# A change to a kernel

A Trainium2 kernel in raw Bass. Each change is traced through the code before it is run; then its result is given, and at the end why.

## The kernel

This version passes the check below. Parts that the changes do not touch are left out, as marked.

~~~python
from contextlib import ExitStack
import concourse.bass as bass
from concourse import mybir
ALU = mybir.AluOpType
ACT = mybir.ActivationFunctionType
F32 = mybir.dt.float32
F32R = mybir.dt.float32r
I32 = mybir.dt.int32
P = 128
BANK = 512
STEPS = 5
EPS = 1e-5
NEG_BIG = 9000000000000000.0
SLOTS = 11264
Z, R, H = 0, 1, 2
def gat_ggnn_kernel(nc, x, adj, a, in_W, in_b, out_W, out_b, r_W, r_b, z_W, z_b, h_W, h_b,
                    o1_W, o1_b, o2_W, o2_b, out):
    N, DIM = x.shape
    assert DIM == 2 * P and N % 2 == 0
    NT = -(-N // P)
    LAST = N - (NT - 1) * P
    rows = [P] * (NT - 1) + [LAST]
    FT = NT - 1
    G3 = 3 * DIM
    TPC = BANK // P
    starts = list(range(0, N, BANK))
    chunks = [(c0, min(BANK, N - c0)) for c0 in starts]
    NC = len(chunks)
    LC = NC - 1
# ... lines 30 to 33 left out
    x1_dram = nc.dram_tensor("x1_scratch", (N, DIM), F32).ap()
    ctx = ExitStack()
    with ctx:
        base = -(-nc.sbuf_base // 32) * 32
        def place(name, shape, dtype, offset):
            words = 1
            for n in shape[1:]:
                words *= n
            offset += offset % 8
            assert base + offset + 4 * words <= nc.sbuf_usable_end, (name, offset)
            return nc.alloc_sbuf_tensor_at(name, shape, dtype, offset=base + offset, align_bytes=8), \
                offset + 4 * words
        A_rows, at = place("A_rows", [P, NT, N], F32R, 0)
        cols_at = at
        A_cols, at = place("A_cols", [P, NT, N], F32R, at)
        ident_r, at = place("ident_r", [P, P], F32R, at)
        ones, at = place("ones", [P, P], F32R, at)
        beta, at = place("beta", [P, 2, 6], F32, at)
        gate_b, at = place("gate_b", [P, 6], F32, at)
        arena = at
        W_hi, at = place("W_hi", [P, 6, G3], F32R, arena)
        W_lo, at = place("W_lo", [P, 6, G3], F32R, at)
        nodes_at = at
        S_hi, lo_at = place("S_hi", [P, NT, DIM], F32R, nodes_at)
        S_lo, at = place("S_lo", [P, NT, DIM], F32R, lo_at)
        ST, at = place("ST", [P, 2, N], F32, at)
        uv_at = at
        UV_hi, at = place("UV_hi", [P, 4, BANK], F32R, at)
        UV_lo, at = place("UV_lo", [P, 4, BANK], F32R, at)
        SC_hi, at = place("SC_hi", [P, 2, BANK], F32R, at)
        SC_lo, at = place("SC_lo", [P, 2, BANK], F32R, at)
        tmp, at = place("tmp", [P, BANK], F32, at)
        degree_at = at
        DEG, at = place("DEG", [P, 2, N], F32, at)
        scores, at = place("scores", [P, 2, N], F32, arena)
        leaky, at = place("leaky", [P, 1, N], F32, at)
        b_row, at = place("b_row", [P, N], F32, at)
        centred, at = place("centred", [P, NT, DIM], F32, at)
        assert at <= nodes_at
        PT, at = place("PT", [P, 2, NT, P], F32, nodes_at)
        h, at = place("h", [P, NT, DIM], F32, lo_at)
        product, at = place("product", [P, NT, DIM], F32, nodes_at)
        W_f32, at = place("W_f32", [P, 6, G3], F32, uv_at)
        X, at = place("X", [P, NT, DIM], F32, at)
        assert at <= degree_at + 4 * N
        at = uv_at - 4 * chunks[LC][1]
        stats, at = place("stats", [P, NT, 6], F32, at)
        mean_var, at = place("mean_var", [P, NT, 2], F32, at)
        std, at = place("std", [P, NT], F32, at)
        neg_mean, at = place("neg_mean", [P, NT], F32, at)
        rstd, at = place("rstd", [P, NT], F32, at)
        newton, at = place("newton", [P, NT], F32, at)
        a_col, at = place("a_col", [P, NT], F32, at)
        b_col, at = place("b_col", [P, NT], F32, at)
        row_max, at = place("row_max", [P, NT], F32, at)
        neg_max, at = place("neg_max", [P, NT], F32, at)
        row_sum, at = place("row_sum", [P, NT], F32, at)
        warm, at = place("warm", [P, 2], F32, at)
        inv_sum, at = place("inv_sum", [P, NT], F32, at)
        assert at <= uv_at
        gate_nat, at = place("gate_nat", [P, 3, 2, G3], F32, cols_at)
        gate_T, at = place("gate_T", [P, 4, G3], F32, at)
        msg_nat, at = place("msg_nat", [P, 2, 2, DIM], F32, at)
        msg_bias, at = place("msg_bias", [P, 2, DIM], F32, at)
        bias_product, at = place("bias_product", [P, 12, DIM], F32, at)
        a_bc, at = place("a_bc", [P, 2, DIM], F32, at)
        assert at <= 2 * cols_at
        o_nat, at = place("o_nat", [P, 2, 2, DIM], F32, 0)
        o_T, at = place("o_T", [P, 2, 2, DIM], F32, at)
        o1_bias, at = place("o1_bias", [P, 2], F32, at)
        o2_bias, at = place("o2_bias", [P, DIM], F32, at)
        x1_back, at = place("x1_back", [P, NT, DIM], F32, at)
        result, at = place("result", [P, NT, DIM], F32, at)
        assert at <= cols_at
        YT, at = place("YT", [P, 2, N], F32, cols_at)
        def f32(ap):
            return ap.bitcast(F32)
        ident = f32(ident_r[:, :])
        uvp = ctx.enter_context(nc.psum_tensor("uvp", [P, 4, BANK], F32))
        gp = ctx.enter_context(nc.psum_tensor("gp", [P, 4, BANK], F32))
        def sem(name):
            return ctx.enter_context(nc.semaphore(name))
        a_in, msg_in, bias_in, gate_b_in = sem("a_in"), sem("msg_in"), sem("bias_in"), sem("gate_b_in")
        x_in = [sem(f"x_in{q}") for q in range(NC)]
        gate_in = [sem(f"gate_in{g}") for g in range(3)]
# ... lines 119 to 121 left out
        var_ready, std_ready = sem("var_ready"), sem("std_ready")
        mean_ready, centred_ready = sem("mean_ready"), sem("centred_ready")
        b_ready, b_full, b_copied, a_ready = sem("b_ready"), sem("b_full"), sem("b_copied"), sem("a_ready")
        wt_full, wt_copied = sem("wt_full"), sem("wt_copied")
        fused_full, fused_copied = sem("fused_full"), sem("fused_copied")
        beta_ready, h_ready = sem("beta_ready"), sem("h_ready")
        at_full, at_copied = sem("at_full"), sem("at_copied")
        leaky_ready, score_ready, prob_ready = sem("leaky_ready"), sem("score_ready"), sem("prob_ready")
        pt_full, pt_copied = sem("pt_full"), sem("pt_copied")
        att_full, x1_ready = sem("att_full"), sem("x1_ready")
        w_hi_ready, w_ready = sem("w_hi_ready"), sem("w_ready")
        ln2_ready, ln2_T_full, st_ready = (sem(n) for n in
                                                        ("ln2_ready", "ln2_T_full", "st_ready"))
        degree_full, degree_ready = sem("degree_full"), sem("degree_ready")
# ... lines 136 to 141 left out
        updated = sem("updated")
        t_full, t_hi, t_ready = sem("t_full"), sem("t_hi"), sem("t_ready")
        oT_full, oT_copied, y_full, y_ready = sem("oT_full"), sem("oT_copied"), sem("y_full"), sem("y_ready")
        r_out_full, x1b_ready, result_ready = sem("r_out_full"), sem("x1b_ready"), sem("result_ready")
        dve_done, loop_done = sem("dve_done"), sem("loop_done")
        pool_done = sem("pool_done")
        b_banks = [uvp[:, 2, :], uvp[:, 3, :], gp[:, 2, :]]
        y_banks = [uvp[:, 2, :], uvp[:, 3, :], uvp[:, 0, :], uvp[:, 1, :], gp[:, 0, :], gp[:, 1, :]]
        out_banks = [gp[:, 2, :], gp[:, 3, :], uvp[:, 2, :], uvp[:, 3, :]]
        ln2_banks = [uvp[:, 0, :], uvp[:, 1, :], uvp[:, 2, :], uvp[:, 3, :], gp[:, 3, :], uvp[:, 0, :]]
        fills = [list(range(q, min(q + TPC, NT))) for q in range(0, NT, TPC)]
        NF = len(fills)
        block = ctx.enter_context(nc.Block())
        @block.sync
        def _(sp):
            gates = ((Z, z_W, z_b), (R, r_W, r_b), (H, h_W, h_b))
            for q in range(NC):
                t0, t1 = chunk_tiles[q][0], min(chunk_tiles[q][-1] + 1, FT)
                sp.dma_start(X[:, t0:t1, :],
                             x[t0 * P:t1 * P, :].rearrange("(t p) d -> p t d", p=P)).then_inc(x_in[q], 16)
                if q == 0:
                    sp.dma_start(a_bc[:, :, :].rearrange("p k d -> p (k d)"),
                                 a.rearrange("k o -> o k").to_broadcast([P, 2 * DIM])).then_inc(a_in, 16)
                if q == LC:
                    sp.dma_start(X[0:LAST, FT, :], x[FT * P:N, :]).then_inc(x_in[LC], 16)
                g, w, _ = gates[q]
                sp.dma_start(gate_nat[:, g, :, :], w.rearrange("(c p) k -> p c k", p=P)).then_inc(gate_in[g], 16)
            for k, w in enumerate((in_W, out_W)):
                sp.dma_start(msg_nat[:, k, :, :], w.rearrange("(c p) k -> p c k", p=P)).then_inc(msg_in, 16)
            for k, b in enumerate((in_b, out_b)):
                sp.dma_start(msg_bias[:, k, :], b.rearrange("(o m) -> o m", o=1).to_broadcast([P, DIM])).then_inc(bias_in, 16)
            with nc.allow_non_contiguous_dma(reason="256 biases, one to a partition"):
                for g, _, b in gates:
                    sp.dma_start(gate_b[:, 2 * g:2 * g + 2], b.rearrange("(c p) -> p c", p=P)).then_inc(gate_b_in, 16)
            for t in range(NT):
                sp.wait_ge(x1_ready, t + 1)
                sp.dma_start(x1_dram[t * P:t * P + rows[t], :], X[0:rows[t], t, :]).then_inc(x1_out, 16)
            sp.wait_ge(uv_full, 4 * NC * STEPS)
            for k, w in enumerate((o1_W, o2_W)):
                sp.dma_start(o_nat[:, k, :, :], w.rearrange("(c p) k -> p c k", p=P)).then_inc(o_in, 16)
            with nc.allow_non_contiguous_dma(reason="256 biases, one to a partition"):
                sp.dma_start(o1_bias[:, :], o1_b.rearrange("(c p) -> p c", p=P)).then_inc(o_in, 16)
            sp.dma_start(o2_bias[:, :], o2_b.rearrange("(o m) -> o m", o=1).to_broadcast([P, DIM])).then_inc(x1_in, 16)
            sp.dma_start(x1_back[:, 0:FT, :], x1_dram[0:FT * P, :].rearrange("(t p) d -> p t d", p=P)).then_inc(x1_in, 16)
            sp.dma_start(x1_back[0:LAST, FT, :], x1_dram[FT * P:N, :]).then_inc(x1_in, 16)
            n = 0
            for t in range(0, NT, 2):
                n += 1
                sp.wait_ge(result_ready, min(t + 2, NT))
                if t + 1 < FT:
                    sp.dma_start(out[t * P:(t + 2) * P, :].rearrange("(t p) d -> p t d", p=P),
                                 result[:, t:t + 2, :]).then_inc(result_out, 16)
                else:
                    sp.dma_start(out[t * P:t * P + rows[t], :], result[0:rows[t], t, :]).then_inc(result_out, 16)
                    if t + 1 < NT:
                        n += 1
                        sp.dma_start(out[FT * P:N, :], result[0:LAST, FT, :]).then_inc(result_out, 16)
            sp.wait_ge(result_out, 16 * n)
            sp.wait_ge(x1_out, 16 * NT)
        @block.gpsimd
        def _(pool):
            pool.memset(ident, 0.0).then_inc(pool_done, 1)
            pool.wait_ge(pool_done, 1)
            pool.affine_select(out=ident_r[:, :], in_=ident, compare_op=ALU.not_equal, fill=1.0,
                               base=0, pattern=[[-1, P]], channel_multiplier=1).then_inc(ident_ready, 1)
            pool.memset(f32(ones[:, :]), 1.0).then_inc(ident_ready, 1)
            pool.wait_ge(gate_in[H], 16)
            for t in range(NT):
                pool.dma_start(A_rows[0:rows[t], t, :], adj[t * P:t * P + rows[t], :]).then_inc(adj_in[t], 16)
        @block.scalar
        def _(act):
            act.wait_ge(ident_ready, 2)
            act.activation(warm[:, 0:1], f32(ones[:, 0:1]), ACT.Sqrt)
            for c in range(NC):
                act.wait_ge(mean_ready, c + 1)
                for t in chunk_tiles[c]:
                    act.activation(centred[0:rows[t], t, :], X[0:rows[t], t, :], ACT.Relu,
                                   bias=neg_mean[0:rows[t], t:t + 1]).then_inc(centred_ready, 1)
                if c == LC:
                    act.wait_ge(var_ready, 1)
                    act.activation(std[:, :], mean_var[:, :, 1], ACT.Sqrt).then_inc(std_ready, 1)
                g = c
                for pair in range(3):
                    f = 3 * g + pair
                    act.wait_ge(wt_full, f + 1)
                    dst = gate_T if pair < 2 else W_f32
                    kk = 2 * pair if pair < 2 else 4
                    act.activation(dst[:, kk:kk + 2, g * DIM:(g + 1) * DIM],
                                   gp[:, f % 4, :].rearrange("p (k m) -> p k m", k=2), ACT.Copy).then_inc(wt_copied, 1)
            act.activation(warm[:, 1:2], f32(ones[:, 0:1]), ACT.Exp)
            def fused(kt):
                act.wait_ge(fused_full, 2 * kt + 1)
                act.activation(W_f32[:, kt, 0:BANK], uvp[:, kt, :], ACT.Copy).then_inc(fused_copied, 1)
                act.wait_ge(fused_full, 2 * kt + 2)
                act.activation(W_f32[:, kt, BANK:G3], gp[:, kt, 0:G3 - BANK], ACT.Copy).then_inc(fused_copied, 1)
            def leaky_scores(t):
                if t >= 1:
                    act.wait_ge(score_ready, t)
                act.activation(leaky[0:rows[t], 0, :], b_row[0:rows[t], :], ACT.Identity,
                               bias=a_col[0:rows[t], t:t + 1]).then_inc(leaky_ready, 1)
            def scale_h(tiles):
                for t in tiles:
                    p = rows[t]
                    act.activation(h[0:p, t, :], centred[0:p, t, :], ACT.Identity,
                                   scale=rstd[0:p, t:t + 1]).then_inc(h_ready, 1)
            fused(0)
            for q, tiles in enumerate(fills):
                n = min(N, (tiles[-1] + 1) * P) - tiles[0] * P
                act.wait_ge(b_full, q + 1)
                act.activation(b_row[:, tiles[0] * P:tiles[0] * P + n], b_banks[q][:, 0:n], ACT.Copy).then_inc(b_copied, 1)
            act.wait_ge(b_copied, NF)
            act.wait_ge(a_ready, 1)
            leaky_scores(0)
            fused(1)
            scale_h(range(0, NT // 2))
            fused(2)
            def columns(t):
                p = rows[t]
                for q, tiles in enumerate(fills):
                    act.wait_ge(at_full, NF * t + q + 1)
                    full = [k for k in tiles if k < FT]
                    last = act.activation(A_cols[:, full[0]:full[-1] + 1, t * P:t * P + p],
                                          gp[:, q, 0:len(full) * P].rearrange("p (k i) -> p k i", i=P)[:, :, 0:p],
                                          ACT.Copy)
                    if FT in tiles:
                        last = act.activation(A_cols[0:LAST, FT, t * P:t * P + p],
                                              gp[0:LAST, q, (FT - tiles[0]) * P:(FT - tiles[0]) * P + p],
                                              ACT.Copy)
                    last.then_inc(at_copied, 1)
            for t in range(NT):
                p = rows[t]
                act.wait_ge(score_ready, t + 1)
                act.activation(scores[0:p, t % 2, :], scores[0:p, t % 2, :], ACT.Exp,
                               bias=neg_max[0:p, t:t + 1],
                               accum_out=row_sum[0:p, t:t + 1]).then_inc(prob_ready, 1)
                if t + 1 < NT:
                    leaky_scores(t + 1)
                if t == 0:
                    fused(3)
                    scale_h(range(NT // 2, NT))
                if t == 1:
                    columns(1)
                if t >= 2:
                    act.wait_ge(att_full, t - 1)
                for q, tiles in enumerate(fills):
                    act.wait_ge(pt_full, NF * t + q + 1)
                    full = [k for k in tiles if k < FT]
                    last = act.activation(PT[:, t % 2, full[0]:full[-1] + 1, 0:p],
# ... lines 290 to 295 left out
                    last.then_inc(pt_copied, 1)
                if t == 0:
                    act.wait_ge(beta_ready, 12)
                    columns(0)
                elif t + 1 < NT:
                    columns(t + 1)
            act.wait_ge(pt_full, NF * NT)
            act.wait_ge(score_ready, NT)
            for g in range(3):
                act.activation(W_hi[:, :, g * DIM:(g + 1) * DIM], W_f32[:, :, g * DIM:(g + 1) * DIM],
                               ACT.Copy).then_inc(w_hi_ready, 1)
            act.wait_ge(var_ready, 2)
            act.activation(std[:, :], mean_var[:, :, 1], ACT.Sqrt).then_inc(std_ready, 1)
            for c, (c0, n) in enumerate(chunks):
                act.wait_ge(degree_full, c + 1)
                act.activation(DEG[:, 1, c0:c0 + n], gp[:, c, 0:n], ACT.Copy).then_inc(degree_ready, 1)
            for f in range(2 * NC):
                c, m = divmod(f, 2)
                c0, n = chunks[c]
                bank = ln2_banks[f][:, 0:n]
                act.wait_ge(ln2_T_full, f + 1)
                act.activation(ST[:, m, c0:c0 + n], bank, ACT.Relu).then_inc(st_ready, 1)
            act.wait_ge(w_ready, 3)
            act.wait_ge(degree_full, 2 * NC)
            act.wait_ge(x1_out, 16 * NT)
            for c, (c0, n) in enumerate(chunks):
                act.activation(DEG[:, 0, c0:c0 + n], gp[:, c, 0:n], ACT.Copy).then_inc(degree_ready, 1)
            with act.Fori(0, STEPS) as step:
                def state_hi(k, bank, t0, count, p):
                    act.wait_ge(t_full, step * 6 + k + 1)
                    act.activation(S_hi[0:p, t0:t0 + count, :],
                                   bank[0:p, 0:count * DIM].rearrange("p (t d) -> p t d", d=DIM),
                                   ACT.Copy).then_inc(t_hi, 1)
                state_hi(0, gp[:, 2, :], late_tiles[0], len(late_tiles) - 1, P)
                state_hi(1, gp[:, 3, :], FT, 1, LAST)
                for c, (c0, n) in enumerate(chunks):
                    for b in range(4):
                        act.wait_ge(uv_full, step * 12 + 4 * c + b + 1)
                        act.activation(UV_hi[:, b, 0:n], uvp[:, b, 0:n], ACT.Copy).then_inc(uv_hi, 1)
                    for m in range(2):
                        act.wait_ge(r_sum, step * 6 + 2 * c + m + 1)
# ... lines 337 to 349 left out
            for k in range(2):
                act.wait_ge(oT_full, k + 1)
                act.activation(o_T[:, k, :, :], uvp[:, k, :].rearrange("p (c m) -> p c m", c=2),
                               ACT.Copy).then_inc(oT_copied, 1)
            for f in range(2 * NC):
                c, m = divmod(f, 2)
# ... lines 356 to 360 left out
        def _(dve):
            chain = [0]
            def then(instruction):
                chain[0] += 1
                instruction.then_inc(dve_done, 1)
                dve.wait_ge(dve_done, chain[0])
            def statistics(tiles):
                for t in tiles:
                    last = dve.bn_stats(stats[0:rows[t], t, :], X[0:rows[t], t, :])
                then(last)
                for t in tiles:
                    last = dve.bn_aggr(mean_var[0:rows[t], t, :], stats[0:rows[t], t, :])
                return last
            def deviation():
                dve.tensor_scalar(mean_var[:, :, 1], mean_var[:, :, 1], EPS, None, ALU.add).then_inc(var_ready, 1)
            def reciprocal_deviation(turn):
                dve.wait_ge(std_ready, turn)
                then(dve.reciprocal(rstd[:, :], std[:, :]))
                then(dve.tensor_tensor(newton[:, :], rstd[:, :], rstd[:, :], ALU.mult))
                then(dve.tensor_tensor(newton[:, :], newton[:, :], mean_var[:, :, 1], ALU.mult))
                then(dve.tensor_scalar(newton[:, :], newton[:, :], -0.5, 1.5, ALU.mult, ALU.add))
                then(dve.tensor_tensor(rstd[:, :], rstd[:, :], newton[:, :], ALU.mult))
            def apply_a(half, col, t):
                p = rows[t]
                return dve.tensor_tensor_reduce(product[0:p, t, :], centred[0:p, t, :], a_bc[0:p, half, :], 1.0, 0.0,
                                                ALU.mult, ALU.add, col[0:p, t:t + 1])
            def normalise(t):
                p = rows[t]
                return dve.tensor_scalar(h[0:p, t, :], X[0:p, t, :], mean_var[0:p, t, 0:1], rstd[0:p, t:t + 1],
                                         ALU.subtract, ALU.mult)
            def penalty(t):
                p = rows[t]
                s = scores[0:p, t % 2, :]
                dve.wait_ge(adj_in[t], 16)
                if t >= 2:
                    dve.wait_ge(pt_full, NF * (t - 1))
                then(dve.tensor_scalar(s, f32(A_rows[0:p, t, :]), 0.0, NEG_BIG, ALU.is_le, ALU.mult))
            def score(t):
                p = rows[t]
                s = scores[0:p, t % 2, :]
                dve.wait_ge(leaky_ready, t + 1)
                then(dve.scalar_tensor_tensor(leaky[0:p, 0, :], leaky[0:p, 0, :], 0.01, leaky[0:p, 0, :],
                                              ALU.mult, ALU.max))
                then(dve.tensor_tensor_reduce(s, leaky[0:p, 0, :], s, 1.0, -3.0e38,
                                              ALU.subtract, ALU.max, row_max[0:p, t:t + 1]))
                dve.tensor_scalar(neg_max[0:p, t:t + 1], row_max[0:p, t:t + 1], -1.0, None,
                                  ALU.mult).then_inc(score_ready, 1)
            def residual(t):
                p = rows[t]
                bank = uvp[0:p, 3, 0:DIM] if t % 2 == 0 else gp[0:p, 3, 0:DIM]
                dve.wait_ge(prob_ready, t + 1)
                then(dve.reciprocal(inv_sum[0:p, t:t + 1], row_sum[0:p, t:t + 1]))
                dve.wait_ge(att_full, t + 1)
                last = dve.scalar_tensor_tensor(X[0:p, t, :], bank, inv_sum[0:p, t:t + 1], X[0:p, t, :],
                                                ALU.mult, ALU.add)
                last.then_inc(x1_ready, 1)
                dve.wait_ge(x1_ready, t + 1)
                return statistics([t])
# ... lines 419 to 421 left out
            def apply_b(c):
                for t in chunk_tiles[c]:
                    dve.wait_ge(centred_ready, t + 1)
                    last = apply_a(1, b_col, t)
                return last
            dve.wait_ge(a_in, 16)
            for c, tiles in enumerate(chunk_tiles):
                dve.wait_ge(x_in[c], 32 if c == LC else 16)
                then(statistics(tiles))
                dve.tensor_scalar(neg_mean[:, tiles[0]:tiles[-1] + 1], mean_var[:, tiles[0]:tiles[-1] + 1, 0], -1.0,
                                  None, ALU.mult).then_inc(mean_ready, 1)
                if c == LC:
                    deviation()
                if c >= 1:
                    apply_b(c - 1)
            then(apply_b(LC))
            reciprocal_deviation(1)
            dve.tensor_tensor(b_col[:, :], b_col[:, :], rstd[:, :], ALU.mult).then_inc(b_ready, 1)
            dve.wait_ge(b_ready, 1)
            for t in range(NT):
                last = apply_a(0, a_col, t)
            then(last)
            dve.tensor_tensor(a_col[:, :], a_col[:, :], rstd[:, :], ALU.mult).then_inc(a_ready, 1)
            penalty(0)
            dve.wait_ge(bias_in, 32)
            for g in range(3):
                dve.wait_ge(gate_in[g], 16)
                if g == 1:
                    score(0)
                for k in range(2):
                    for m in range(2):
                        i = 2 * g + m
                        dve.tensor_tensor_reduce(bias_product[:, 6 * k + i, :], gate_nat[:, g, m, k * DIM:(k + 1) * DIM],
                                                 msg_bias[:, k, :], 1.0, 0.0, ALU.mult, ALU.add,
                                                 beta[:, k, i:i + 1]).then_inc(beta_ready, 1)
            for t in range(NT):
                if t + 1 < NT:
                    penalty(t + 1)
                    score(t + 1)
                if t >= 1:
                    residual(t - 1)
            then(residual(NT - 1))
            deviation()
            reciprocal_deviation(2)
            dve.wait_ge(att_full, NT)
            for t in range(NT):
                normalise(t).then_inc(ln2_ready, 1)
            early = len(early_tiles)
            dve.wait_ge(ln2_ready, early)
            then(dve.tensor_scalar(S_hi[:, 0:early, :], h[:, 0:early, :], 0.0, None, ALU.max))
            dve.wait_ge(ln2_T_full, 2 * LC)
            dve.scalar_tensor_tensor(S_lo[:, 0:early, :], h[:, 0:early, :], 0.0, f32(S_hi[:, 0:early, :]),
                                     ALU.max, ALU.subtract).then_inc(t_ready, 1)
# ... lines 475 to 483 left out
            with dve.Fori(0, STEPS) as step:
                links = [0]
                per_step = 13 * NC
                def link(instruction):
                    links[0] += 1
                    instruction.then_inc(loop_done, 1)
                    dve.wait_ge(loop_done, step * per_step + links[0])
                def split_chunk(c):
                    c0, n = chunks[c]
                    link(dve.tensor_copy(SC_hi[:, :, 0:n], ST[:, :, c0:c0 + n]))
                    dve.tensor_tensor(SC_lo[:, :, 0:n], ST[:, :, c0:c0 + n], f32(SC_hi[:, :, 0:n]),
                                      ALU.subtract).then_inc(sc_ready, 1)
                def state_lo(k, bank, t0, count, p):
                    dve.wait_ge(t_hi, step * 6 + k + 1)
                    dve.tensor_tensor(S_lo[0:p, t0:t0 + count, :],
                                      bank[0:p, 0:count * DIM].rearrange("p (t d) -> p t d", d=DIM),
                                      f32(S_hi[0:p, t0:t0 + count, :]), ALU.subtract).then_inc(t_ready, 1)
                def add_degrees(full, sums, g, b0, c):
                    c0, n = chunks[c]
                    for m in range(2):
                        bank = gp[:, b0 + m, 0:n]
                        dve.wait_ge(full, step * 6 + 2 * c + m + 1)
                        if c == 0 and g == R and m == 0:
                            dve.wait_ge(degree_ready, 2 * NC)
                        link(dve.scalar_tensor_tensor(bank, DEG[:, 1, c0:c0 + n], beta[:, 0, 2 * g + m:2 * g + m + 1],
                                                      bank, ALU.mult, ALU.add))
                        dve.scalar_tensor_tensor(bank, DEG[:, 0, c0:c0 + n], beta[:, 1, 2 * g + m:2 * g + m + 1],
                                                 bank, ALU.mult, ALU.add).then_inc(sums, 1)
                split_chunk(0)
                state_lo(0, gp[:, 2, :], late_tiles[0], len(late_tiles) - 1, P)
                state_lo(1, gp[:, 3, :], FT, 1, LAST)
                for c, (c0, n) in enumerate(chunks):
                    for b in range(4):
# ... lines 517 to 558 left out
                dve.wait_ge(r_out_full, t + 1)
                dve.tensor_tensor(result[0:p, t, :], out_banks[t % 4][0:p, 0:DIM], x1_back[0:p, t, :],
                                  ALU.add).then_inc(result_ready, 1)
        @block.tensor
        def _(pe):
            pe.wait_ge(ident_ready, 2)
            for f in range(9):
                g, pair = divmod(f, 3)
                if pair == 0:
                    pe.wait_ge(gate_in[g], 16)
                if f >= 4:
                    pe.wait_ge(wt_copied, f - 3)
                for kk in range(2):
                    for m in range(2):
                        k0 = (2 * pair + kk) * P
                        last = pe.transpose(gp[:, f % 4, kk * DIM + m * P:kk * DIM + (m + 1) * P],
                                            gate_nat[:, g, m, k0:k0 + P], ident)
                last.then_inc(wt_full, 1)
            def fuse(kt):
                k, half = divmod(kt, 2)
                for bank, c0, n in ((uvp, 0, BANK), (gp, BANK, G3 - BANK)):
                    for tt in range(2):
                        last = pe.matmul(bank[:, kt, 0:n], msg_nat[:, k, tt, half * P:(half + 1) * P],
                                         gate_T[:, 2 * k + tt, c0:c0 + n], start=(tt == 0), stop=(tt == 1))
                    last.then_inc(fused_full, 1)
            pe.wait_ge(msg_in, 32)
            pe.wait_ge(wt_copied, 9)
            fuse(0)
            pe.wait_ge(b_ready, 1)
            for q, tiles in enumerate(fills):
                for t in tiles:
                    p = rows[t]
                    last = pe.matmul(b_banks[q][:, (t - tiles[0]) * P:(t - tiles[0]) * P + p],
                                     b_col[0:p, t:t + 1].to_broadcast([p, P]), f32(ident_r[0:p, 0:p]),
                                     start=True, stop=True)
                last.then_inc(b_full, 1)
            fuse(1)
            pe.wait_ge(b_copied, NF)
            fuse(2)
            def transpose_adjacency(t):
                p = rows[t]
                pe.wait_ge(adj_in[t], 16)
                for q, tiles in enumerate(fills):
                    if t >= 1:
                        pe.wait_ge(at_copied, NF * (t - 1) + q + 1)
                    else:
                        pe.wait_ge(fused_copied, 2 * q + 2)
                    for k in tiles:
                        last = pe.transpose(gp[0:rows[k], q, (k - tiles[0]) * P:(k - tiles[0]) * P + p].bitcast(F32R),
                                            A_rows[0:p, t, k * P:k * P + rows[k]], ident_r[0:p, 0:p])
                    last.then_inc(at_full, 1)
            transpose_adjacency(0)
            fuse(3)
            pe.wait_ge(fused_copied, 8)
            for t in range(NT):
                p = rows[t]
                pe.wait_ge(prob_ready, t + 1)
                for q, tiles in enumerate(fills):
                    if t >= 1:
                        pe.wait_ge(pt_copied, NF * (t - 1) + q + 1)
                    for k in tiles:
                        last = pe.transpose(uvp[0:rows[k], q, (k - tiles[0]) * P:(k - tiles[0]) * P + p],
# ... lines 621 to 627 left out
                for k in range(NT):
                    if k % TPC == 0:
                        pe.wait_ge(pt_copied, NF * t + k // TPC + 1)
                    if t == 0:
                        pe.wait_ge(h_ready, k + 1)
                    last = pe.matmul(bank, PT[0:rows[k], t % 2, k, 0:p], h[0:rows[k], k, :],
                                     start=(k == 0), stop=(k == NT - 1))
                last.then_inc(att_full, 1)
                if t == 0:
                    transpose_adjacency(1)
            def degrees(A):
                for c, (c0, n) in enumerate(chunks):
                    if A is A_rows:
                        pe.wait_ge(degree_ready, c + 1)
                    for t in range(NT):
                        last = pe.matmul(gp[:, c, 0:n], ones[0:rows[t], :], A[0:rows[t], t, c0:c0 + n],
                                         start=(t == 0), stop=(t == NT - 1))
                    last.then_inc(degree_full, 1)
            pe.wait_ge(at_copied, NF * NT)
            degrees(A_cols)
            for f in range(2 * NC):
                c, m = divmod(f, 2)
                bank = ln2_banks[f]
                if f == 0:
                    pe.wait_ge(x1_ready, NT)
                if f == 5:
                    pe.wait_ge(st_ready, 1)
                for t in chunk_tiles[c]:
                    p = rows[t]
                    i0 = t * P - chunks[c][0]
                    pe.wait_ge(ln2_ready, t + 1)
                    last = pe.transpose(bank[:, i0:i0 + p], h[0:p, t, m * P:(m + 1) * P], f32(ident_r[0:p, 0:p]))
                last.then_inc(ln2_T_full, 1)
            degrees(A_rows)
            pe.wait_ge(st_ready, 2 * NC)
            with pe.Fori(0, STEPS) as step:
                def propagate(b, c, tiles, first, final):
                    c0, n = chunks[c]
                    m = b % 2
                    A = A_cols if b < 2 else A_rows
                    for t in tiles:
                        p = rows[t]
                        for part in (S_hi, S_lo):
                            ins = pe.matmul(uvp[:, b, 0:n], part[0:p, t, m * P:(m + 1) * P], A[0:p, t, c0:c0 + n],
                                            start=(first and t == tiles[0] and part is S_hi),
                                            stop=(final and t == tiles[-1] and part is S_lo))
                    if final:
                        ins.then_inc(uv_full, 1)
                def transpose_state(bank, tiles, column=0):
                    for i, t in enumerate(tiles):
                        p = rows[t]
                        for m in range(2):
                            ins = pe.transpose(bank[0:p, i * DIM + m * P:i * DIM + (m + 1) * P],
                                               ST[:, m, t * P:t * P + p], ident)
                    ins.then_inc(t_full, 1)
                def gate(bank, n, g, m, operands, first, final):
                    cols = slice(g * DIM + m * P, g * DIM + (m + 1) * P)
                    for i, (kt, hi, lo) in enumerate(operands):
                        for j, (w, v) in enumerate(((W_hi, hi), (W_hi, lo), (W_lo, hi))):
                            ins = pe.matmul(bank, w[:, kt, cols], v, start=(first and i == 0 and j == 0),
                                            stop=(final and i == len(operands) - 1 and j == 2))
                    return ins
# ... lines 690 to 692 left out
                pe.wait_ge(updated, step * 6 + 1)
                pe.wait_ge(degree_ready, 2 * NC)
                transpose_state(gp[:, 2, :], late_tiles[:-1])
                transpose_state(gp[:, 3, :], late_tiles[-1:])
                propagate(3, 0, early_tiles, True, False)
                pe.wait_ge(t_ready, step * 6 + 3)
                for c, (c0, n) in enumerate(chunks):
# ... lines 700 to 716 left out
                    for m in range(2):
                        gate(gp[:, m, 0:n], n, R, m, message, False, True).then_inc(r_full, 1)
                    if c == LC:
                        for k in range(4):
# ... lines 721 to 755 left out
_INS = ['x', 'adj', 'L0_gnn_a', 'L1_gnn_in_W', 'L1_gnn_in_b', 'L1_gnn_out_W', 'L1_gnn_out_b', 'L1_gnn_r_W',
        'L1_gnn_r_b', 'L1_gnn_z_W', 'L1_gnn_z_b', 'L1_gnn_h_W', 'L1_gnn_h_b', 'L1_gnn_o1_W', 'L1_gnn_o1_b',
        'L1_gnn_o2_W', 'L1_gnn_o2_b']
def kernel(**inputs):
# ... lines 760 to 765 left out
    for name in _INS:
        a = _np.ascontiguousarray(inputs[name])
        arrays[f"in_{name}_dram"] = a
        args.append(nc.dram_tensor(f"in_{name}_dram", a.shape, _mybir.dt.from_np(a.dtype), kind="ExternalInput").ap())
    args.append(nc.dram_tensor("out_0_dram", inputs['x'].shape, _mybir.dt.float32, kind="ExternalOutput").ap())
# ... lines 771 to 774 left out
~~~

## The check

Each version is built for the chip and then run in the instruction-level simulator with its race detector on. The run must end, and the outputs must be finite and agree with the reference within bounds. A version can fail by a data race, a semaphore race, a deadlock, NaN or inf, wrong values, a read of memory that it has not written, or a refusal by the build. The simulator fills memory that was never written with NaN and refuses most reads of bytes that still belong to an earlier tile.

## Change 1, to the kernel above

~~~diff
--- before.py
+++ after.py
@@ -68,6 +68,7 @@
         scores, at = place("scores", [P, 2, N], F32, arena)
         leaky, at = place("leaky", [P, 1, N], F32, at)
         b_row, at = place("b_row", [P, N], F32, at)
+        row_copy, _ = place("row_copy", [P, N], F32, at)
         centred, at = place("centred", [P, NT, DIM], F32, at)
         assert at <= nodes_at
         PT, at = place("PT", [P, 2, NT, P], F32, nodes_at)
@@ -88,6 +89,7 @@
         row_max, at = place("row_max", [P, NT], F32, at)
         neg_max, at = place("neg_max", [P, NT], F32, at)
         row_sum, at = place("row_sum", [P, NT], F32, at)
+        degree_col, at = place("degree_col", [P, NT], F32, at)
         warm, at = place("warm", [P, 2], F32, at)
         inv_sum, at = place("inv_sum", [P, NT], F32, at)
         assert at <= uv_at
@@ -125,6 +127,7 @@
         wt_full, wt_copied = sem("wt_full"), sem("wt_copied")
         fused_full, fused_copied = sem("fused_full"), sem("fused_copied")
         beta_ready, h_ready = sem("beta_ready"), sem("h_ready")
+        row_summed, row_summed_odd = sem("row_summed"), sem("row_summed_odd")
         at_full, at_copied = sem("at_full"), sem("at_copied")
         leaky_ready, score_ready, prob_ready = sem("leaky_ready"), sem("score_ready"), sem("prob_ready")
         pt_full, pt_copied = sem("pt_full"), sem("pt_copied")
@@ -145,7 +148,7 @@
         r_out_full, x1b_ready, result_ready = sem("r_out_full"), sem("x1b_ready"), sem("result_ready")
         dve_done, loop_done = sem("dve_done"), sem("loop_done")
         pool_done = sem("pool_done")
-        b_banks = [uvp[:, 2, :], uvp[:, 3, :], gp[:, 2, :]]
+        b_banks = [uvp[:, 2, :], uvp[:, 3, :], gp[:, 1, :]]
         y_banks = [uvp[:, 2, :], uvp[:, 3, :], uvp[:, 0, :], uvp[:, 1, :], gp[:, 0, :], gp[:, 1, :]]
         out_banks = [gp[:, 2, :], gp[:, 3, :], uvp[:, 2, :], uvp[:, 3, :]]
         ln2_banks = [uvp[:, 0, :], uvp[:, 1, :], uvp[:, 2, :], uvp[:, 3, :], gp[:, 3, :], uvp[:, 0, :]]
@@ -164,10 +167,10 @@
                                  a.rearrange("k o -> o k").to_broadcast([P, 2 * DIM])).then_inc(a_in, 16)
                 if q == LC:
                     sp.dma_start(X[0:LAST, FT, :], x[FT * P:N, :]).then_inc(x_in[LC], 16)
+                    for k, w in enumerate((in_W, out_W)):
+                        sp.dma_start(msg_nat[:, k, :, :], w.rearrange("(c p) k -> p c k", p=P)).then_inc(msg_in, 16)
                 g, w, _ = gates[q]
                 sp.dma_start(gate_nat[:, g, :, :], w.rearrange("(c p) k -> p c k", p=P)).then_inc(gate_in[g], 16)
-            for k, w in enumerate((in_W, out_W)):
-                sp.dma_start(msg_nat[:, k, :, :], w.rearrange("(c p) k -> p c k", p=P)).then_inc(msg_in, 16)
             for k, b in enumerate((in_b, out_b)):
                 sp.dma_start(msg_bias[:, k, :], b.rearrange("(o m) -> o m", o=1).to_broadcast([P, DIM])).then_inc(bias_in, 16)
             with nc.allow_non_contiguous_dma(reason="256 biases, one to a partition"):
@@ -212,6 +215,14 @@
         def _(act):
             act.wait_ge(ident_ready, 2)
             act.activation(warm[:, 0:1], f32(ones[:, 0:1]), ACT.Sqrt)
+            def gate_blocks(g):
+                for pair in range(3):
+                    f = 3 * g + pair
+                    act.wait_ge(wt_full, f + 1)
+                    dst = gate_T if pair < 2 else W_f32
+                    kk = 2 * pair if pair < 2 else 4
+                    act.activation(dst[:, kk:kk + 2, g * DIM:(g + 1) * DIM],
+                                   gp[:, f % 4, :].rearrange("p (k m) -> p k m", k=2), ACT.Copy).then_inc(wt_copied, 1)
             for c in range(NC):
                 act.wait_ge(mean_ready, c + 1)
                 for t in chunk_tiles[c]:
@@ -220,21 +231,19 @@
                 if c == LC:
                     act.wait_ge(var_ready, 1)
                     act.activation(std[:, :], mean_var[:, :, 1], ACT.Sqrt).then_inc(std_ready, 1)
-                g = c
-                for pair in range(3):
-                    f = 3 * g + pair
-                    act.wait_ge(wt_full, f + 1)
-                    dst = gate_T if pair < 2 else W_f32
-                    kk = 2 * pair if pair < 2 else 4
-                    act.activation(dst[:, kk:kk + 2, g * DIM:(g + 1) * DIM],
-                                   gp[:, f % 4, :].rearrange("p (k m) -> p k m", k=2), ACT.Copy).then_inc(wt_copied, 1)
+                if c < LC:
+                    gate_blocks(c)
             act.activation(warm[:, 1:2], f32(ones[:, 0:1]), ACT.Exp)
-            def fused(kt):
-                act.wait_ge(fused_full, 2 * kt + 1)
-                act.activation(W_f32[:, kt, 0:BANK], uvp[:, kt, :], ACT.Copy).then_inc(fused_copied, 1)
-                act.wait_ge(fused_full, 2 * kt + 2)
-                act.activation(W_f32[:, kt, BANK:G3], gp[:, kt, 0:G3 - BANK], ACT.Copy).then_inc(fused_copied, 1)
+            def fused(f):
+                act.wait_ge(fused_full, f + 1)
+                if f < 4:
+                    act.activation(W_f32[:, f, 0:BANK], uvp[:, f, :], ACT.Copy).then_inc(fused_copied, 1)
+                else:
+                    act.activation(W_f32[:, f - 4, BANK:G3], gp[:, f - 4, 0:G3 - BANK],
+                                   ACT.Copy).then_inc(fused_copied, 1)
             def leaky_scores(t):
+                if t == 1:
+                    act.wait_ge(a_ready, 2)
                 if t >= 1:
                     act.wait_ge(score_ready, t)
                 act.activation(leaky[0:rows[t], 0, :], b_row[0:rows[t], :], ACT.Identity,
@@ -245,6 +254,7 @@
                     act.activation(h[0:p, t, :], centred[0:p, t, :], ACT.Identity,
                                    scale=rstd[0:p, t:t + 1]).then_inc(h_ready, 1)
             fused(0)
+            fused(1)
             for q, tiles in enumerate(fills):
                 n = min(N, (tiles[-1] + 1) * P) - tiles[0] * P
                 act.wait_ge(b_full, q + 1)
@@ -252,9 +262,12 @@
             act.wait_ge(b_copied, NF)
             act.wait_ge(a_ready, 1)
             leaky_scores(0)
-            fused(1)
+            gate_blocks(H)
+            for f in range(2, 6):
+                fused(f)
             scale_h(range(0, NT // 2))
-            fused(2)
+            fused(6)
+            fused(7)
             def columns(t):
                 p = rows[t]
                 for q, tiles in enumerate(fills):
@@ -277,7 +290,6 @@
                 if t + 1 < NT:
                     leaky_scores(t + 1)
                 if t == 0:
-                    fused(3)
                     scale_h(range(NT // 2, NT))
                 if t == 1:
                     columns(1)
@@ -299,6 +311,13 @@
                     columns(0)
                 elif t + 1 < NT:
                     columns(t + 1)
+                if t % 2 == 0:
+                    if t == 0:
+                        act.wait_ge(h_ready, NT)
+                    else:
+                        act.wait_ge(row_summed, t // 2)
+                    act.activation(row_copy[0:p, :], f32(A_rows[0:p, t, :]), ACT.Copy,
+                                   accum_out=degree_col[0:p, t:t + 1]).then_inc(row_summed, 1)
             act.wait_ge(pt_full, NF * NT)
             act.wait_ge(score_ready, NT)
             for g in range(3):
@@ -438,16 +457,17 @@
             reciprocal_deviation(1)
             dve.tensor_tensor(b_col[:, :], b_col[:, :], rstd[:, :], ALU.mult).then_inc(b_ready, 1)
             dve.wait_ge(b_ready, 1)
-            for t in range(NT):
+            then(apply_a(0, a_col, 0))
+            dve.tensor_tensor(a_col[:, 0:1], a_col[:, 0:1], rstd[:, 0:1], ALU.mult).then_inc(a_ready, 1)
+            for t in range(1, NT):
                 last = apply_a(0, a_col, t)
             then(last)
-            dve.tensor_tensor(a_col[:, :], a_col[:, :], rstd[:, :], ALU.mult).then_inc(a_ready, 1)
+            dve.tensor_tensor(a_col[:, 1:NT], a_col[:, 1:NT], rstd[:, 1:NT], ALU.mult).then_inc(a_ready, 1)
             penalty(0)
+            score(0)
             dve.wait_ge(bias_in, 32)
             for g in range(3):
                 dve.wait_ge(gate_in[g], 16)
-                if g == 1:
-                    score(0)
                 for k in range(2):
                     for m in range(2):
                         i = 2 * g + m
@@ -455,11 +475,14 @@
                                                  msg_bias[:, k, :], 1.0, 0.0, ALU.mult, ALU.add,
                                                  beta[:, k, i:i + 1]).then_inc(beta_ready, 1)
             for t in range(NT):
+                p = rows[t]
                 if t + 1 < NT:
                     penalty(t + 1)
                     score(t + 1)
                 if t >= 1:
                     residual(t - 1)
+                if t % 2:
+                    dve.reduce_sum(degree_col[0:p, t:t + 1], f32(A_rows[0:p, t, :]), mybir.AxisListType.X).then_inc(row_summed_odd, 1)
             then(residual(NT - 1))
             deviation()
             reciprocal_deviation(2)
@@ -505,9 +528,9 @@
                         dve.wait_ge(full, step * 6 + 2 * c + m + 1)
                         if c == 0 and g == R and m == 0:
                             dve.wait_ge(degree_ready, 2 * NC)
-                        link(dve.scalar_tensor_tensor(bank, DEG[:, 1, c0:c0 + n], beta[:, 0, 2 * g + m:2 * g + m + 1],
+                        link(dve.scalar_tensor_tensor(bank, DEG[:, 0, c0:c0 + n], beta[:, 0, 2 * g + m:2 * g + m + 1],
                                                       bank, ALU.mult, ALU.add))
-                        dve.scalar_tensor_tensor(bank, DEG[:, 0, c0:c0 + n], beta[:, 1, 2 * g + m:2 * g + m + 1],
+                        dve.scalar_tensor_tensor(bank, DEG[:, 1, c0:c0 + n], beta[:, 1, 2 * g + m:2 * g + m + 1],
                                                  bank, ALU.mult, ALU.add).then_inc(sums, 1)
                 split_chunk(0)
                 state_lo(0, gp[:, 2, :], late_tiles[0], len(late_tiles) - 1, P)
@@ -562,28 +585,31 @@
         @block.tensor
         def _(pe):
             pe.wait_ge(ident_ready, 2)
-            for f in range(9):
-                g, pair = divmod(f, 3)
-                if pair == 0:
-                    pe.wait_ge(gate_in[g], 16)
-                if f >= 4:
-                    pe.wait_ge(wt_copied, f - 3)
-                for kk in range(2):
-                    for m in range(2):
-                        k0 = (2 * pair + kk) * P
-                        last = pe.transpose(gp[:, f % 4, kk * DIM + m * P:kk * DIM + (m + 1) * P],
-                                            gate_nat[:, g, m, k0:k0 + P], ident)
-                last.then_inc(wt_full, 1)
-            def fuse(kt):
+            def gate_blocks(g):
+                pe.wait_ge(gate_in[g], 16)
+                for pair in range(3):
+                    f = 3 * g + pair
+                    if f >= 4:
+                        pe.wait_ge(wt_copied, f - 3)
+                    for kk in range(2):
+                        for m in range(2):
+                            k0 = (2 * pair + kk) * P
+                            last = pe.transpose(gp[:, f % 4, kk * DIM + m * P:kk * DIM + (m + 1) * P],
+                                                gate_nat[:, g, m, k0:k0 + P], ident)
+                    last.then_inc(wt_full, 1)
+            def fuse(kt, bank, c0, n):
                 k, half = divmod(kt, 2)
-                for bank, c0, n in ((uvp, 0, BANK), (gp, BANK, G3 - BANK)):
-                    for tt in range(2):
-                        last = pe.matmul(bank[:, kt, 0:n], msg_nat[:, k, tt, half * P:(half + 1) * P],
-                                         gate_T[:, 2 * k + tt, c0:c0 + n], start=(tt == 0), stop=(tt == 1))
-                    last.then_inc(fused_full, 1)
+                for tt in range(2):
+                    last = pe.matmul(bank[:, kt, 0:n], msg_nat[:, k, tt, half * P:(half + 1) * P],
+                                     gate_T[:, 2 * k + tt, c0:c0 + n], start=(tt == 0), stop=(tt == 1))
+                last.then_inc(fused_full, 1)
+            assert (Z, R, H) == (0, 1, 2) and 2 * DIM == BANK
+            gate_blocks(Z)
+            gate_blocks(R)
             pe.wait_ge(msg_in, 32)
-            pe.wait_ge(wt_copied, 9)
-            fuse(0)
+            pe.wait_ge(wt_copied, 6)
+            fuse(0, uvp, 0, BANK)
+            fuse(1, uvp, 0, BANK)
             pe.wait_ge(b_ready, 1)
             for q, tiles in enumerate(fills):
                 for t in tiles:
@@ -592,9 +618,13 @@
                                      b_col[0:p, t:t + 1].to_broadcast([p, P]), f32(ident_r[0:p, 0:p]),
                                      start=True, stop=True)
                 last.then_inc(b_full, 1)
-            fuse(1)
+            gate_blocks(H)
             pe.wait_ge(b_copied, NF)
-            fuse(2)
+            fuse(2, uvp, 0, BANK)
+            fuse(3, uvp, 0, BANK)
+            pe.wait_ge(wt_copied, 9)
+            for kt in range(4):
+                fuse(kt, gp, BANK, G3 - BANK)
             def transpose_adjacency(t):
                 p = rows[t]
                 pe.wait_ge(adj_in[t], 16)
@@ -602,13 +632,12 @@
                     if t >= 1:
                         pe.wait_ge(at_copied, NF * (t - 1) + q + 1)
                     else:
-                        pe.wait_ge(fused_copied, 2 * q + 2)
+                        pe.wait_ge(fused_copied, 5 + q)
                     for k in tiles:
                         last = pe.transpose(gp[0:rows[k], q, (k - tiles[0]) * P:(k - tiles[0]) * P + p].bitcast(F32R),
                                             A_rows[0:p, t, k * P:k * P + rows[k]], ident_r[0:p, 0:p])
                     last.then_inc(at_full, 1)
             transpose_adjacency(0)
-            fuse(3)
             pe.wait_ge(fused_copied, 8)
             for t in range(NT):
                 p = rows[t]
@@ -635,16 +664,12 @@
                 last.then_inc(att_full, 1)
                 if t == 0:
                     transpose_adjacency(1)
-            def degrees(A):
-                for c, (c0, n) in enumerate(chunks):
-                    if A is A_rows:
-                        pe.wait_ge(degree_ready, c + 1)
-                    for t in range(NT):
-                        last = pe.matmul(gp[:, c, 0:n], ones[0:rows[t], :], A[0:rows[t], t, c0:c0 + n],
-                                         start=(t == 0), stop=(t == NT - 1))
-                    last.then_inc(degree_full, 1)
-            pe.wait_ge(at_copied, NF * NT)
-            degrees(A_cols)
+            for c, (c0, n) in enumerate(chunks):
+                pe.wait_ge(at_copied, NF * (NT - 1) + c + 1)
+                for t in range(NT):
+                    last = pe.matmul(gp[:, c, 0:n], ones[0:rows[t], :], A_rows[0:rows[t], t, c0:c0 + n],
+                                     start=(t == 0), stop=(t == NT - 1))
+                last.then_inc(degree_full, 1)
             for f in range(2 * NC):
                 c, m = divmod(f, 2)
                 bank = ln2_banks[f]
@@ -658,7 +683,16 @@
                     pe.wait_ge(ln2_ready, t + 1)
                     last = pe.transpose(bank[:, i0:i0 + p], h[0:p, t, m * P:(m + 1) * P], f32(ident_r[0:p, 0:p]))
                 last.then_inc(ln2_T_full, 1)
-            degrees(A_rows)
+            pe.wait_ge(row_summed, -(-NT // 2))
+            pe.wait_ge(row_summed_odd, NT // 2)
+            for q, tiles in enumerate(fills):
+                pe.wait_ge(degree_ready, q + 1)
+                for t in tiles:
+                    p = rows[t]
+                    last = pe.matmul(gp[:, q, (t - tiles[0]) * P:(t - tiles[0]) * P + p],
+                                     degree_col[0:p, t:t + 1].to_broadcast([p, P]), f32(ident_r[0:p, 0:p]),
+                                     start=True, stop=True)
+                last.then_inc(degree_full, 1)
             pe.wait_ge(st_ready, 2 * NC)
             with pe.Fori(0, STEPS) as step:
                 def propagate(b, c, tiles, first, final):
~~~

### Trace

1. The hunks in order.
- `row_copy` [P, N] is placed at `centred`'s offset, and `at` does not advance.
- `degree_col` [P, NT] is added after `row_sum`, inside the statistics area.
- Semaphores `row_summed` and `row_summed_odd` are new.
- `b_banks[2]` moves from gp bank 2 to gp bank 1.
- SP loads `msg_nat` before the last gate.
- ACT splits out `gate_blocks`, runs H after `leaky_scores(0)`, and `fused(f)` handles one bank each. `leaky_scores(1)` waits for `a_ready` 2.
- ACT sums even rows of `A_rows` into `degree_col`, with `row_copy` as the full output.
- DVE splits the `a_col` scaling, moves `score(0)`, and sums odd rows.
- `DEG` indices 0 and 1 swap.
- PE reorders gates and fusing, changes the waits of `transpose_adjacency(0)`, sums `A_rows` over partitions first, then broadcasts `degree_col` into gp.

2. Sizes. `b_banks` holds three entries and `gates[q]` runs over NC, so NC = 3. `late_tiles` fills one bank with `len - 1` tiles. The persistent tensors with NT = 11 need about 220 KB against roughly 208 KiB (212992 bytes) usable. With NT = 10 and N = 1280 the sum is 102400 + 1096 + 36864 + 20480 + 10240 + 16384 + 8192 + 2048 + 10240 = 207944, which fits. NT = 10 is therefore likely. The tile lists are in the left-out part, so this stays an inference.

3. Space of the statistics area. It starts at `uv_at - 4 * chunks[LC][1]`. The old sum is 240 + 80 + 10 * 40 + 8 = 728 bytes, and the new one is 768. Room is 4 * (N - 1024). The old assert needs N >= 1206 and the new one needs N >= 1216. N is not printed, so a refusal is possible only in the narrow range from 1206 to 1214.

4. Does `row_copy` destroy live `centred`? Its first write at t = 0 follows `act.wait_ge(h_ready, NT)`, so all `scale_h` reads are complete. DVE's `apply_a` reads end before `a_ready` reaches 2, and ACT waited for that in `leaky_scores(1)`. Its 4N bytes fit within 10240. Successive writes wait on `row_summed` t // 2: t = 2 waits for 1, and t = 8 waits for 4. `row_copy` begins at arena + 16N, at least 19296, above the end of `W_hi` at 18432. No conflict appears there.

5. PSUM banks on PE. Gates Z and R use f = 0..5 in gp banks 0, 1, 2, 3, 0, 1. `wt_copied` 6 precedes the b matmuls, so gp bank 1 is free for `b_banks[2]`. H uses f = 6, 7, 8 in banks 2, 3, 0, waiting for `wt_copied` 3, 4, 5. None is bank 1. `fuse(2, uvp)` and `fuse(3, uvp)` follow `b_copied` 3, and the gp fuses follow `wt_copied` 9. The b matmuls use uvp banks 2 and 3, apart from banks 0 and 1 of the first fuses.

6. Counts of `fused_full`. PE increments it for uvp 0, 1, 2, 3, then gp 0, 1, 2, 3. ACT's `fused(f)` reads uvp f, or gp f - 4 at count f + 1. `transpose_adjacency(0)` waits for 5 + q, which is the copy of gp bank q. Later, 8 frees gp bank 3. The mapping agrees.

7. Could the new order deadlock? PE waits for `b_ready`. DVE needs `centred_ready` and `std_ready`, which ACT issues before `fused(0)`. ACT then needs `b_full`, `a_ready` 1, and `wt_full` 7..9. PE's H transposes wait for SP's load of the H gate and for copies already due. `score(0)` waits for `leaky_ready` 1, and DVE has already issued both `a_ready` increments. No cycle follows.

8. Are the degrees swapped correctly? The first pass now sums `A_rows` over partitions, giving column sums, into `DEG[:, 1]`. The second gives row sums in `DEG[:, 0]`. The old code had the reverse, and `add_degrees` swaps the index with the same betas. The product is unchanged. `DEG[:, 0]` is still written after `x1_out`.

9. Operands of the new sums. ACT's and DVE's rows were loaded under `adj_in[t]`. DVE waits in `penalty(t)`, and ACT follows through `score_ready`. PE waits for `row_summed` 5 and `row_summed_odd` 5, so every column of `degree_col` is written before its first read. Who overwrites it afterwards?

10. `ST` is [P, 2, N] and ends at `uv_at`, so `ST[:, 1, 1024:N]` is exactly the last 4 * (N - 1024) bytes before `uv_at`. `degree_col` sits inside: with NT = 10 it begins 240 + 80 + 9 * 40 - 40 = 640 bytes after the area's start (eight [P, NT] columns come first) and ends at 680. That is within the last chunk's m = 1 half.

11. The writer is `act.activation(ST[:, m, c0:c0 + n], bank, ACT.Relu)` at f = 5, c = 2, m = 1. It waits only for `ln2_T_full` 6. The old residents `rstd` and `mean_var` were last read by `normalise`, which `ln2_ready` orders ahead of the transposes and so ahead of this write.

12. The new reader is PE's second degree pass, placed after the f = 5 transpose that increments `ln2_T_full` to 6. Its waits are `row_summed`, `row_summed_odd` and `degree_ready` q + 1, all met by earlier work. PE waits for `st_ready` 6 only after these matmuls. ACT waits for `degree_full` 6 only after all `st_ready` writes. Nothing therefore makes the f = 5 Relu wait for the ten reads of `degree_col`, and nothing makes the reads precede it. The Trainium skill's overview says engines run independently and are ordered only through semaphores.

13. Correction to step 10: the columns before `degree_col` are `std`, `neg_mean`, `rstd`, `newton`, `a_col`, `b_col`, `row_max`, `neg_max`, `row_sum`, nine in all, so the range is 680 to 720. It remains inside the 768-byte minimum, whatever N passes the assert.

14. Weighing. The unordered pair, PE's stationary read of `degree_col` against ACT's f = 5 write of `ST`, exists on every schedule. Wrong degree sums could also follow if the Relu lands first, but the race detector should meet the pair itself. The assert on space is a smaller chance. The forecast is a data race on SBUF.

Verdict before the run: it fails with a data race (chance of passing: 4 in 100).

### Result

The version failed with a data race.

~~~text
RaceCondition: Single-core race (core 0)
WRITE(ST_59) without proper synchronization with prior op READ(degree_col_87) which is PE instruction #482, but this WRITE is only synchronized with PE instructions through #481.
Prior Instruction I-2043 :  PE Matmult wait:S[degree_ready]>=1 out=[dt.float32@gp_set:[[2048, 128], [1, 128]]] in=[dt.float32@ident_r_51_set:[[128, 128], [1, 128]], dt.float32@degree_col_87_set:[[11, 128], [0, 128]]] start_tensor_calc=True stop_tensor_calc=True tile_size=(128, 128) tile_position=(0, 0) 
Current Instruction I-502 : ACT Activation wait:S[ln2_T_full]>=6 out=[dt.float32@ST_59_set+2378:[[2708, 128], [1, 330]]] in=[dt.float32@uvp_set:[[2048, 128], [1, 330]], 0, 1, 0] func=ActivationFunctionType.Relu  update:S[st_ready]++1
~~~

## Trying a fix

Steps 10 to 13 found this. The message gives `ST_59+2378`, 330 words: `ST[:, 1, 1024:1354]`, hence N = 1354 and NT = 11, not 10. PE #482 reads `degree_col_87`; the Relu waits only for `ln2_T_full` 6. A wait for `degree_full` 6 before that one write covers all eleven reads.

~~~diff
--- before.py
+++ after.py
@@ -334,4 +334,6 @@
                 bank = ln2_banks[f][:, 0:n]
                 act.wait_ge(ln2_T_full, f + 1)
+                if f == 2 * NC - 1:
+                    act.wait_ge(degree_full, 2 * NC)
                 act.activation(ST[:, m, c0:c0 + n], bank, ACT.Relu).then_inc(st_ready, 1)
             act.wait_ge(w_ready, 3)
~~~

The sixth `degree_full` increment sits on the last broadcast matmul, so every read of `degree_col` precedes the overwrite. The new risk is a cycle, but the PE pass needs only `degree_ready` 1 to 3 and the row sums, all issued by ACT and DVE before this wait; `st_ready` 6 is awaited afterwards. No space changes. What remains is a fault hidden in the left-out lines or in later instructions, which seems a small chance. Chance of passing: 90 in 100.

The patched version passed the check.

The pass confirms that the data race is gone and that the new wait closes no cycle; the patched version was not run on a chip. The patch cures the fault and keeps the whole change. It gives up only the overlap of the last Relu with the broadcast matmuls. The code shows another place: the broadcast pass could stand before the `f` = 5 transpose, so that `ln2_T_full` 6 also reports its reads.

## Why change 1 failed

Bytes that two buffers share may be overwritten by another engine only after a semaphore orders that write behind the last read of the earlier one. This follows from the message and from the Trainium skill's overview: engines run in parallel and only semaphores order them. Before the change the degree sums read `A_cols` and `A_rows` directly, so no reader of this area stood after the transposes. A Relu landing first on a chip could turn row degrees into activations (not run).

The trace in hindsight. The forecast was right. Steps 10 to 12 decided it: the overlap with `ST[:, 1, 1024:N]` and the missing wait.

The false numbers follow from a guess at N, except the column count in step 10, which is a miscount.
- Step 2, "NT = 10 is therefore likely": NT is 11. The tensors through `DEG` come to 227928 bytes, and the build accepted them. That is above the skill's roughly 208 KiB usable, a figure that takes off 16 KiB for DMA-descriptor scratch.
- Step 3, "728" and "the new one is 768": with NT = 11 and padding they are 836 and 884 of 1320 bytes, so its limits 1206 and 1216 are false too and the space doubt is settled.
- Step 4, "fit within 10240": `centred` has 11264 bytes, and the 5416 of `row_copy` still fit.
- Step 9, "`row_summed` 5": the wait is for 6.
- Step 10, "eight [P, NT] columns come first": nine, as step 13 says, so its 640 and 680 are false too.
- Step 12, "the ten reads": eleven.
- Step 13, "680 to 720": 784 to 828, which is past its "768-byte minimum" but inside the 1320 bytes.

Steps 2, 3, 4, 9, 10, 12 and 13 rested on the unprinted N.

To carry over. When a new buffer is placed in an overlaid scratch area, find the next writer of those bytes and, if it runs on another engine than the last reader, check that it waits, directly or through a chain of waits, on something raised after the new buffer's last read, not merely after the older residents' last reads.
